# A change to a kernel

A Trainium2 kernel in raw Bass. Each change is traced through the code before it is run; then its result is given, and at the end why.

## The inputs

From the reference program:

~~~python
kernel_name = 'mk_hybrid_d1_jaxref_r4_621779'
_drawn_inputs = setup_inputs
def setup_inputs(seed: int=0):
    np.random.seed(seed)
    _w = jnp.asarray
    def _L0_attn_a_setup():
        import jax, jax.numpy as jnp
        import numpy as np
        NUM_HEADS = 16
        HIDDEN = 256
        HEAD_DIM = HIDDEN // NUM_HEADS
        GROUP_SIZE = 64
        def _attention(q, k, v, head_dim):
            scores = jnp.einsum('bghqd,bghkd->bghqk', q, k) / head_dim ** 0.5
            w = jax.nn.softmax(scores, axis=-1)
            return jnp.einsum('bghqk,bghkd->bghqd', w, v)
        key = jax.random.key(seed)
        k1, k2, k3 = jax.random.split(key, 3)
        hidden_states = jax.random.normal(k1, (2, 2048, HIDDEN), dtype=jnp.float32)
        w_qkv = jax.random.normal(k2, (3 * HIDDEN, HIDDEN), dtype=jnp.float32) * 0.02
        b_qkv = jax.random.normal(k3, (3 * HIDDEN,), dtype=jnp.float32) * 0.02
        return {'hidden_states': hidden_states, 'w_qkv': w_qkv, 'b_qkv': b_qkv}
    _L0_attn_a_in = _L0_attn_a_setup()
    def _L0_attn_b_setup():
        import jax, jax.numpy as jnp
        import numpy as np
        HIDDEN = 256
        HEADS = 16
        BATCH = 2
        SEQ = 512
        key = jax.random.key(seed)
        k1, k2, k3 = jax.random.split(key, 3)
        x = jax.random.normal(k1, (BATCH, SEQ, HIDDEN), dtype=jnp.float32)
        w_qkv = jax.random.normal(k2, (3 * HIDDEN, HIDDEN), dtype=jnp.float32)
        w_o = jax.random.normal(k3, (HIDDEN, HIDDEN), dtype=jnp.float32)
        return {'x': x, 'w_qkv': w_qkv, 'w_o': w_o}
    _L0_attn_b_in = _L0_attn_b_setup()
    def _L0_ffn_setup():
        import jax, jax.numpy as jnp
        import numpy as np
        key = jax.random.key(seed)
        k1, k2, k3, k4 = jax.random.split(key, 4)
        B, T, M = (4, 512, 256)
        E, F = (16, 1024)
        x = jax.random.normal(k1, (B, T, M), dtype=jnp.float32) * 0.02
        Wg = jax.random.normal(k2, (M, E), dtype=jnp.float32) * 0.02
        w1 = jax.random.normal(k3, (E, M, F), dtype=jnp.float32) * 0.02
        w2 = jax.random.normal(k4, (E, F, M), dtype=jnp.float32) * 0.02
        return {'x': x, 'Wg': Wg, 'w1': w1, 'w2': w2}
    _L0_ffn_in = _L0_ffn_setup()
    _d = {'L0_attn_a_hidden_states': _L0_attn_a_in['hidden_states'], 'L0_attn_a_w_qkv': _L0_attn_a_in['w_qkv'], 'L0_attn_a_b_qkv': _L0_attn_a_in['b_qkv'], 'L0_attn_b_w_qkv': _L0_attn_b_in['w_qkv'], 'L0_attn_b_w_o': _L0_attn_b_in['w_o'], 'L0_ffn_Wg': _L0_ffn_in['Wg'], 'L0_ffn_w1': _L0_ffn_in['w1'], 'L0_ffn_w2': _L0_ffn_in['w2']}
    _x0 = _d['L0_attn_a_hidden_states']
    _d['L0_attn_a_hidden_states'] = jax.random.normal(jax.random.fold_in(jax.random.key(seed), 1), (16, 1024, 256), dtype=_x0.dtype)
    del _x0
    return _d
def setup_inputs(seed=0):
    import zlib
    import numpy as np
    out = dict(_drawn_inputs(seed))
    spreads = {}
    factors = {}
    for name, (base, spread) in spreads.items():
        noise = np.random.default_rng([zlib.crc32(name.encode()), seed]).standard_normal(out[name].shape)
        drawn = base * np.exp(spread * noise) if base else spread * noise
        out[name] = jnp.asarray(drawn.astype(out[name].dtype))
    for name, factor in factors.items():
        out[name] = (out[name] * factor).astype(out[name].dtype)
    return out
~~~

## The kernel

This version passes the check below. Parts that the changes do not touch are left out, as marked.

~~~python
from contextlib import ExitStack
import concourse.bass as bass
from concourse import mybir
ALU = mybir.AluOpType
ACT = mybir.ActivationFunctionType
AX_X = mybir.AxisListType.X
F32 = mybir.dt.float32
F32R = mybir.dt.float32r
BF16 = mybir.dt.bfloat16
U32 = mybir.dt.uint32
EPS = 1e-5
def tools(nc, ctx, stage):
    own = []
    def sb(name, shape, dt):
        return ctx.enter_context(nc.sbuf_tensor(f"{stage}_{name}", shape, dt))
    def ps(name, shape):
        return ctx.enter_context(nc.psum_tensor(f"{stage}_{name}", shape, F32))
    def sem(name):
        own.append(nc.alloc_semaphore(f"{stage}_{name}"))
        return own[-1]
# ... lines 21 to 25 left out
def row(view, g):
    if isinstance(g, int):
        return view[g]
    letters = "a b c d e"[:2 * (len(view.shape) - 1) - 1]
    return view[bass.ds(g, 1)].rearrange(f"o {letters} -> (o {letters[0]}){letters[1:]}")
def after(eng, sem, value):
    if isinstance(value, int) and value <= 0:
        return
    eng.wait_ge(sem, value)
def groups(eng, n, body, apart=1):
# ... lines 36 to 45 left out
    def __init__(self, eng, sem, per, before=0):
        self.eng, self.sem, self.per, self.before, self.n = eng, sem, per, before, 0
# ... lines 48 to 56 left out
def three_pass(nc, out, operands, start=True, stop=True, **kw):
    last = None
    products = [p for a_hi, a_lo, b_hi, b_lo in operands for p in ((a_hi, b_hi), (a_hi, b_lo), (a_lo, b_hi))]
    for n, (a, b) in enumerate(products):
        last = nc.tensor.matmul(out, a, b, start=start and n == 0, stop=stop and n == len(products) - 1, **kw)
    return last
class Shared:
    def __init__(self, nc, ctx):
        self.ident = ctx.enter_context(nc.sbuf_tensor("ident", [128, 128], F32))
# ... lines 66 to 77 left out
    def settle(self, eng):
        eng.sem_inc(self.settled, 1)
def window_attention_stage(nc, T, x, wT, bias, att):
    N, D = x.shape
    G = 512
    NG = N // G
    H, HD, W = 16, 16, 32
# ... lines 85 to 87 left out
    with ExitStack() as ctx:
        sb, ps, sem = tools(nc, ctx, "a")
        X = [sb(f"x{s}", [128, 4, D], F32) for s in range(2)]
# ... lines 91 to 102 left out
        O = [sb(f"o{s}", [128, H, HD], F32) for s in range(2)]
# ... lines 104 to 110 left out
        w_hi = sb("w_hi", [128, 2, 3 * D], F32R)
        w_lo = sb("w_lo", [128, 2, 3 * D], F32R)
# ... lines 113 to 121 left out
        x_loaded, att_stored = [sem("x_loaded0"), sem("x_loaded1")], [sem("att_stored0"), sem("att_stored1")]
# ... lines 123 to 125 left out
        s_done, s_shifted, p_ready, pc_ready = sem("s_done"), sem("s_shifted"), sem("p_ready"), sem("pc_ready")
        pt_dve_ready, pt_act_ready = sem("pt_dve_ready"), sem("pt_act_ready")
        pv_done, oT_ready, turned = sem("pv_done"), sem("oT_ready"), sem("turned")
        o_ready, o_used, dve_seq, pool_seq = sem("o_ready"), sem("o_used"), sem("dve_seq"), sem("pool_seq")
# ... lines 130 to 182 left out
        def _(act):
# ... lines 184 to 205 left out
            def spread_keys(g, s, heads):
# ... lines 207 to 209 left out
                for h in range(*heads):
                    last = nc.scalar.activation(KBD[s][:, 0, :, h, :], KT[:, 0, :].rearrange("p (w k) -> p w k", w=NW), ACT.Copy,
                                                scale=head_mask[:, h:h + 1])
                if heads[1] == 8:
                    last.then_inc(first_keys_ready, 1)
            def exps(n, b):
                act.wait_ge(s_shifted, n + 1)
                nc.scalar.activation(PR[b][:], PR[b][:], ACT.Exp, scale=HD ** -0.5).then_inc(p_ready, 1)
# ... lines 218 to 234 left out
            def group(g, s, i):
                for t in range(4):
                    n = 4 * g + t
                    ahead = not last_ones(g, 1)
# ... lines 239 to 367 left out
        def _(pe):
# ... lines 369 to 376 left out
            def project(g, part):
# ... lines 378 to 384 left out
                else:
                    tok = slice(128 * (part - 4), 128 * (part - 4) + 128)
                    three_pass(nc, psQ[part % 2][:, 0:D], [(xhi[:, k, tok], xlo[:, k, tok], w_hi[:, k, 2 * D:], w_lo[:, k, 2 * D:])
                                                           for k in range(2)]).then_inc(proj_done, 1)
            def scores(g, s, t):
# ... lines 390 to 394 left out
                for c in range(2):
                    for w in range(4):
                        tok = slice(128 * t + 32 * w, 128 * t + 32 * w + 32)
# ... lines 398 to 400 left out
            def values(g, s, t):
                n = 4 * g + t
                if t == 0:
                    pe.wait_ge(proj_taken, 8 * g + 8)
                pe.wait_ge(pt_dve_ready, n + 1)
                pe.wait_ge(pt_act_ready, n + 1)
                after(pe, oT_ready, n)
                for c in range(4):
                    for h in range(4):
                        last = nc.tensor.matmul(psO[32 * h:32 * h + 32, c, :], VA[s][:, t, 4 * c + h, :], PT[t % 2][:, 4 * c + h, :],
                                                start=True, stop=True)
                last.then_inc(pv_done, 1)
# ... lines 413 to 452 left out
def routing_stage(nc, T, R, stage, x, Wg, table, att=None, x_out=None):
    N, D = x.shape
# ... lines 455 to 457 left out
    NG = N // G
# ... lines 459 to 464 left out
    with ExitStack() as ctx:
        sb, ps, sem = tools(nc, ctx, stage)
        X = [sb(f"x{s}", [128, TI, D], F32) for s in range(2)]
# ... lines 468 to 485 left out
        best = sb("best", [128, TI], F32)
# ... lines 487 to 490 left out
        first = sb("first", [128, TI], F32)
# ... lines 492 to 499 left out
        earlier = sb("earlier", [128, 128], BF16)
# ... lines 501 to 506 left out
        x_loaded = [sem(f"x_loaded{s}") for s in range(2)]
# ... lines 508 to 583 left out
        def _(dve):
# ... lines 585 to 587 left out
            def add_attention(g, s, i, t):
# ... lines 589 to 594 left out
                nc.vector.tensor_tensor(XO[s][:, t, :].rearrange("p (c d) -> p c d", d=16), X[s][:, t, :].rearrange("p (c d) -> p c d", d=16),
                                        A[s][:, :, t, :], ALU.add).then_inc(xo_ready, 1)
            def measure(g, s, i, t):
# ... lines 598 to 602 left out
                elif t == 0:
                    dve.wait_ge(x_loaded[s], 16 * (i + 1))
# ... lines 605 to 615 left out
            def normalise(g, s, i, t):
                if t == 0:
                    dve.wait_ge(rstd_ready, g + 1)
                    after(dve, xT_done, g - 1)
                last = nc.vector.tensor_scalar(XN[s][:, t, :], XO[s][:, t, :], mv[:, t, 0:1], rstd[:, t:t + 1], ALU.subtract, ALU.mult)
                if t == TI - 1:
                    last.then_inc(xn_ready, 1)
# ... lines 623 to 629 left out
            def group(g, s, i):
                ahead = next_is_there(g, 2)
# ... lines 632 to 642 left out
                nc.vector.tensor_tensor(below[:], psL[s][:], bc(mx), ALU.subtract).then_inc(below_ready, 1)
# ... lines 644 to 661 left out
                nc.vector.tensor_tensor(counted[1 - s][:], counted[s][:], count[:], ALU.add).then_inc(onehot_ready, 1)
# ... lines 663 to 666 left out
                nc.vector.reduce_sum(total[:], expd[:], AX_X).then_inc(total_ready, 1)
# ... lines 668 to 685 left out
                nc.vector.tensor_tensor(target_row[s][:], target[:], spot[:], ALU.add).then_inc(targets_ready, 1)
# ... lines 687 to 726 left out
def expert_stage(nc, T, R, stage, x, table, w1, w2):
    N = x.shape[0]
    E, D, F = w1.shape
# ... lines 730 to 732 left out
    NG = E * C // G
    NF = F // 128
    with ExitStack() as ctx:
        sb, ps, sem = tools(nc, ctx, stage)
        slots = sb("slots", [128, NG, TI, 2], U32)
        index = [sb(f"index{q}", [128, TI], U32) for q in range(4)]
# ... lines 739 to 755 left out
        Y = [sb(f"y{s}", [128, TI, D], F32) for s in range(2)]
        psT = ps("psT", [128, 2, 512])
        psH = [ps(f"psH{s}", [128, 512]) for s in range(2)]
        psE = [ps(f"psE{s}", [128, 4, D]) for s in range(2)]
# ... lines 760 to 765 left out
        h_used, y_ready, cleared = sem("h_used"), sem("y_ready"), sem("cleared")
        block = ctx.enter_context(nc.Block())
        def load_weights(sp, e):
            sp.dma_start(w1_raw[:], row(w1.rearrange("e (k p) f -> e p k f", p=128), e)).then_inc(w_loaded, 16)
            sp.dma_start(w2_raw[:], row(w2.rearrange("e (f p) d -> e p f d", p=128), e)).then_inc(w_loaded, 16)
# ... lines 771 to 790 left out
        def _(pool):
# ... lines 792 to 804 left out
            def scatter(g, s, q):
                pool.wait_ge(y_ready, g + 1)
# ... lines 807 to 822 left out
        def _(act):
# ... lines 824 to 826 left out
            def split_x_hi(g, s):
                act.wait_ge(xT_done, g + 1)
                after(act, h_done, NF * (g - 1))
                nc.scalar.activation(xhi[s][:], psT[:, :, 0:G], ACT.Copy).then_inc(hi_ready, 1)
            def split_w_hi(s, e, c):
# ... lines 832 to 835 left out
                nc.scalar.activation(quarter(hi[s], part), quarter(raw, part), ACT.Copy).then_inc(hi_written, 1)
# ... lines 837 to 855 left out
        def _(dve):
# ... lines 857 to 871 left out
            def normalise(g, q):
                dve.wait_ge(std_ready, g + 1)
                nc.vector.reciprocal(rstd[:], std[:]).then_inc(rstd_ready, 1)
                dve.wait_ge(rstd_ready, g + 1)
                after(dve, xT_done, g)
                for t in range(TI):
                    last = nc.vector.tensor_scalar(XN[:, t, :], XG[q][:, t, :], mv[:, t, 0:1], rstd[:, t:t + 1], ALU.subtract, ALU.mult)
                last.then_inc(xn_ready, 1)
            def split_x_lo(g, s):
                dve.wait_ge(hi_ready, g + 1)
                nc.vector.tensor_tensor(xlo[s][:], psT[:, :, 0:G], xhi[s][:].bitcast(F32), ALU.subtract).then_inc(lo_ready, 1)
            def split_w_lo(s, e, c):
                dve.wait_ge(hi_written, 4 * e + c + 1)
                raw, hi, lo, part = QUARTERS[c]
                nc.vector.tensor_tensor(quarter(lo[s], part), quarter(raw, part), quarter(hi[s], part).bitcast(F32),
                                        ALU.subtract).then_inc(w_ready, 1)
            def add_outputs(g, s, e, q):
# ... lines 889 to 893 left out
                last.then_inc(y_ready, 1)
# ... lines 895 to 907 left out
            def group(g, s, e, ws, q, turn):
                for f in range(NF):
                    dve.wait_ge(h_hi_ready, NF * g + f + 1)
                    nc.vector.scalar_tensor_tensor(out=h_lo[f % 2][:], in0=psH[f % 2][:, 0:G], scalar=0.0,
                                                   in1=h_hi[f % 2][:].bitcast(F32), op0=ALU.max, op1=ALU.subtract).then_inc(h_lo_ready, 1)
# ... lines 913 to 931 left out
        def _(pe):
# ... lines 933 to 948 left out
            def down(g, s, e, ws, f):
# ... lines 950 to 954 left out
                for t in range(TI):
                    tok = slice(128 * t, 128 * t + 128)
# ... lines 957 to 971 left out
def projection_stage(nc, T, stage, x, wT, qk, v):
    N, D = x.shape
    G = 512
    NG = N // G
    H, HD = 16, 16
# ... lines 977 to 979 left out
    with ExitStack() as ctx:
        sb, ps, sem = tools(nc, ctx, stage)
        X = [sb(f"x{s}", [128, 4, D], F32) for s in range(2)]
# ... lines 983 to 993 left out
        w_hi = sb("w_hi", [128, 2, 3 * D], F32R)
        w_lo = sb("w_lo", [128, 2, 3 * D], F32R)
# ... lines 996 to 999 left out
        x_loaded, qkv_stored = [sem(f"x_loaded{s}") for s in range(2)], [sem(f"qkv_stored{s}") for s in range(2)]
# ... lines 1001 to 1008 left out
        def _(sp):
            sp.dma_start(w_raw[:], wT.rearrange("(k p) n -> p k n", p=128)).then_inc(w_loaded, 16)
            for g in range(2):
                sp.dma_start(X[g][:], xg_[g]).then_inc(x_loaded[g], 16)
            def store_qkv(g, s, i):
                half = slice(G * s, G * s + G)
                sp.wait_ge(qk_lo_ready, 4 * g + 4)
                for part in range(2):
                    cs = slice(2 * part, 2 * part + 2)
                    for r, buf in ((2 * part, QKH), (2 * part + 1, QKL)):
                        sp.dma_start(row(qkb, i)[r, :, half].rearrange("(c p) n -> p c n", p=128), buf[s][:, cs, :].bitcast(F32)).then_inc(qkv_stored[s], 16)
                sp.wait_ge(v_ready, 2 * g + 2)
                sp.dma_start(row(vb, i)[:, :, 4 * s:4 * s + 4, :], VA[s][:]).then_inc(qkv_stored[s], 16)
            def group(g, s, i):
                if next_is_there(g, 2):
                    sp.wait_ge(xn_ready, g + 1)
                    sp.dma_start(X[s][:], row(xg_, g + 2)).then_inc(x_loaded[s], 16)
# ... lines 1026 to 1039 left out
        def _(act):
# ... lines 1041 to 1044 left out
            def split_hi(g, s):
                act.wait_ge(xT_done, g + 1)
                after(act, v_done, 2 * g - 2)
                nc.scalar.activation(xhi[s][:], psT[:], ACT.Copy).then_inc(hi_ready, 1)
# ... lines 1049 to 1051 left out
            def group(g, s, i):
                after(act, qkv_stored[s], 80 * i)
                for c in range(4):
                    act.wait_ge(qk_done, 4 * g + c + 1)
                    nc.scalar.activation(QKH[s][:, c, :], psQ[c % 2][:], ACT.Copy, scale=D ** -0.5).then_inc(qk_hi_ready, 1)
                    if c == 2 and next_is_there(g):
                        split_hi(g + 1, 1 - s)
                for c in range(2):
                    act.wait_ge(v_done, 2 * g + c + 1)
                    nc.scalar.activation(VA[s][:, :, 2 * c:2 * c + 2, 0:HD].rearrange("p h t d -> p t h d"),
                                         psV[c][:].rearrange("p t (h d) -> p t h d", h=H), ACT.Copy, scale=D ** -0.5).then_inc(v_ready, 1)
# ... lines 1063 to 1066 left out
        def _(dve):
            dve.wait_ge(w_loaded, 16)
            nc.vector.tensor_copy(w_hi[:], w_raw[:]).then_inc(w_hi_ready, 1)
            dve.wait_ge(w_hi_ready, 1)
            nc.vector.tensor_tensor(w_lo[:], w_raw[:], w_hi[:].bitcast(F32), ALU.subtract).then_inc(w_ready, 1)
            def measure(g, s, i):
                dve.wait_ge(x_loaded[s], 16 * (i + 1))
# ... lines 1074 to 1083 left out
            def normalise(g, s):
                dve.wait_ge(std_ready, g + 1)
                nc.vector.reciprocal(rstd[:], std[:]).then_inc(rstd_ready, 1)
                dve.wait_ge(rstd_ready, g + 1)
                after(dve, xT_done, g - 1)
                for t in range(4):
                    last = nc.vector.tensor_scalar(XN[s][:, t, :], X[s][:, t, :], mv[:, t, 0:1], rstd[:, t:t + 1],
                                                   ALU.subtract, ALU.mult)
                last.then_inc(xn_ready, 1)
            def split_lo(g, s):
                dve.wait_ge(hi_ready, g + 1)
                nc.vector.tensor_tensor(xlo[s][:], psT[:], xhi[s][:].bitcast(F32), ALU.subtract).then_inc(lo_ready, 1)
# ... lines 1096 to 1102 left out
            def group(g, s, i):
                for c in range(4):
                    dve.wait_ge(qk_hi_ready, 4 * g + c + 1)
                    nc.vector.scalar_tensor_tensor(out=QKL[s][:, c, :], in0=psQ[c % 2][:], scalar=D ** -0.5,
                                                   in1=QKH[s][:, c, :].bitcast(F32), op0=ALU.mult, op1=ALU.subtract).then_inc(qk_lo_ready, 1)
# ... lines 1108 to 1118 left out
        def _(pe):
# ... lines 1120 to 1128 left out
            def group(g, s, i):
                pe.wait_ge(lo_ready, g + 1)
                for c in range(4):
                    after(pe, qk_lo_ready, 4 * g + c - 1)
                    three_pass(nc, psQ[c % 2][:], [(w_hi[:, k, 128 * c:128 * c + 128], w_lo[:, k, 128 * c:128 * c + 128],
# ... lines 1134 to 1136 left out
                for c in range(2):
                    after(pe, v_ready, 2 * g + c - 1)
                    for t in range(2):
                        tok = slice(256 * c + 128 * t, 256 * c + 128 * t + 128)
                        last = three_pass(nc, psV[c][:, t, :], [(xhi[s][:, k, tok], xlo[s][:, k, tok], w_hi[:, k, 2 * D:], w_lo[:, k, 2 * D:])
                                                                for k in range(2)])
                    last.then_inc(v_done, 1)
            groups(pe, NG, group)
def attention_stage(nc, T, stage, x, qk, v, woT, out):
    N, D = x.shape
    S = 1024
    B = N // S
    H, HD = 16, 16
    PB = H // 2
    NP = B * PB
    KC = S // 128
# ... lines 1153 to 1160 stand in the diff
        sb, ps, sem = tools(nc, ctx, stage)
        Q = [sb(f"q{j}", [128, S], F32R) for j in range(4)]
        K = [sb(f"k{j}", [128, S], F32R) for j in range(4)]
        V = [sb(f"v{j}", [128, 2, KC, 32], F32) for j in range(4)]
        P = sb("p", [128, 4 * KC, 512], F32)
        best = [sb(f"best{s}", [128, 2, 2, KC], F32) for s in range(2)]
        mx = [sb(f"mx{s}", [128, 2 * KC], F32) for s in range(2)]
        nm = [sb(f"nm{s}", [2 * KC, 128], F32) for s in range(2)]
        nm_hi = [sb(f"nm_hi{s}", [2 * KC, 128], F32R) for s in range(2)]
        nm_lo = [sb(f"nm_lo{s}", [2 * KC, 128], F32R) for s in range(2)]
# ... lines 1171 to 1181 stand in the diff
        psM = [ps(f"psM{s}", [128, 2, 512]) for s in range(2)]
        psE = ps("psE", [128, 3, 512])
        psO = ps("psO", [128, 512])
# ... lines 1185 to 1191 stand in the diff
        oT_ready, t_done, o_ready, rden_ready = sem("oT_ready"), sem("t_done"), sem("o_ready"), sem("rden_ready")
        xo_done, xo_taken, xo_hi_ready, xo_lo_ready = sem("xo_done"), sem("xo_taken"), sem("xo_hi_ready"), sem("xo_lo_ready")
# ... lines 1194 to 1205 stand in the diff
            return isinstance(p, int) and p <= 0
        def batches(eng, pair):
# ... lines 1208 to 1225 stand in the diff
                for a in range(2):
                    r = 64 * a
                    sp.dma_start(Q[j][r:r + 32, :].bitcast(F32), row(qkp, pp)[a, 0:2]).then_inc(qkv_loaded[j], 16)
                    sp.dma_start(Q[j][r + 32:r + 48, :].bitcast(F32), row(qkp, pp)[a, 0]).then_inc(qkv_loaded[j], 16)
                    sp.dma_start(K[j][r:r + 16, :].bitcast(F32), row(qkp, pp)[a, 2]).then_inc(qkv_loaded[j], 16)
                    sp.dma_start(K[j][r + 16:r + 48, :].bitcast(F32), row(qkp, pp)[a, 2:4]).then_inc(qkv_loaded[j], 16)
                sp.dma_start(V[j][:], row(vp, pp)).then_inc(qkv_loaded[j], 16)
            def load_max(pp, j):
                sp.wait_ge(nm_lo_ready, pp + 1)
                for a in range(2):
# ... lines 1236 to 1254 stand in the diff
                    after(sp, e_done, pp * NG)
                    T.settle(sp)
                    after(sp, pv_done, pp * KC)
                    T.settle(sp)
# ... lines 1259 to 1270 stand in the diff
                for a in range(2):
                    last = nc.gpsimd.memset(K[j][64 * a + 32:64 * a + 64, :].bitcast(F32), 1.0)
            last.then_inc(ones_ready, 1)
            def split_max(p, j, turn_before):
                s = j % 2
                pool.wait_ge(nm_ready, p + 1)
                after(pool, max_loaded[(j + 2) % 4], turn_before * 64)
                T.settle(pool)
# ... lines 1279 to 1315 stand in the diff
            nc.scalar.activation(w_hi[:], w_raw[:], ACT.Copy).then_inc(w_hi_ready, 1)
            def take_max(p, j):
                act.wait_ge(mT_done, p + 1)
                after(act, nm_lo_ready, p - 1)
                nc.scalar.activation(nm[j % 2][:], psE[0:2 * KC, 2, 0:128], ACT.Copy, scale=-1.0).then_inc(nm_ready, 1)
            def exps(pp, g):
                u, n = GROUPS[g]
                act.wait_ge(e_done, NG * pp + g + 1)
                if (u + n - 1) % 4 < n:
                    after(act, pv_done, KC * (pp - 1) + (u + n - 1) // 4 + 1)
                src = psE[:, 0:2, :] if n == 2 else psE[:, 2:3, :]
                nc.scalar.activation(P[:, u:u + n, :], src, ACT.Exp, scale=HD ** -0.5).then_inc(p_ready, 1)
            def take_values(p):
# ... lines 1329 to 1375 stand in the diff
                                            best[j % 2][:, 1].rearrange("p a q -> p (a q)"), ALU.max).then_inc(mx_ready, 1)
            def normalise(p, pb, b):
                dve.wait_ge(t_done, p + 1)
# ... lines 1379 to 1399 stand in the diff
        def _(pe):
            def scores_by_query(mp, j, turn, qt, h):
                if qt == 0 and h == 0:
                    pe.wait_ge(qkv_loaded[j], (turn + 1) * 144)
                after(pe, m_taken, 16 * mp + 2 * qt + h - 1)
                for a in range(2):
                    r = slice(64 * a, 64 * a + QROW)
                    last = nc.tensor.matmul(psM[h][:, a, :], Q[j][r, 128 * qt:128 * qt + 128], K[j][r, 512 * h:512 * h + 512],
                                            start=True, stop=True)
                last.then_inc(m_done, 1)
            def max_rows(p, j):
                pe.wait_ge(mx_ready, p + 1)
                nc.tensor.transpose(psE[0:2 * KC, 2, 0:128], mx[j % 2][:], T.ident[:]).then_inc(mT_done, 1)
            def scores_by_key(pp, j, turn, g):
                u0, n = GROUPS[g]
                if g == 0:
                    pe.wait_ge(max_loaded[j], (turn + 1) * 64)
                after(pe, p_ready, NG * pp + (g - 1 if g >= 2 else (0 if g == 0 else -1)))
                for u in range(u0, u0 + n):
                    kc, half, a = u // 4, u // 2 % 2, u % 2
                    r = slice(64 * a, 64 * a + MROW)
                    last = nc.tensor.matmul(psE[:, u - u0 if n == 2 else 2, :], K[j][r, 128 * kc:128 * kc + 128],
                                            Q[j][r, 512 * half:512 * half + 512], start=True, stop=True)
                last.then_inc(e_done, 1)
            def values(pp, j, kc):
                pe.wait_ge(p_ready, NG * pp + HOLDS[4 * kc + 3] + 1)
                if kc == 0:
                    after(pe, o_ready, pp)
                for a in range(2):
                    for q in range(4):
                        last = nc.tensor.matmul(psO[32 * q:32 * q + 32, 256 * a:256 * a + 256], V[j][:, a, kc, :],
                                                P[:, 4 * kc + 2 * (q // 2) + a, 256 * (q % 2):256 * (q % 2) + 256],
                                                start=kc == 0 and a == 0, stop=kc == KC - 1, skip_group_check=True)
                last.then_inc(pv_done, 1)
            def turn_values(p):
                pe.wait_ge(oT_ready, p + 1)
# ... lines 1436 to 1505 stand in the diff
    NH = N // S * H
    def scratch(name, shape, dt=F32):
        return nc.dram_tensor(f"scratch_{name}", shape, dt, kind="Internal").ap()
    att, x1 = scratch("att", [N, D]), scratch("x1", [N, D])
    qk, v = scratch("qk", [4, NH, 16, S]), scratch("v", [NH, 128, S // 128, 32])
    with ExitStack() as ctx:
        T = Shared(nc, ctx)
        R = Router(nc, ctx, N)
        table = scratch("table", [R.E * R.C, 2], U32)
        window_attention_stage(nc, T, x, wqkv_aT, bqkv_a, att)
        routing_stage(nc, T, R, "r1", x, wg, table, att, x1)
        expert_stage(nc, T, R, "e1", x1, table, w1, w2)
        projection_stage(nc, T, "cp", x1, wqkv_bT, qk, v)
# ... lines 1519 to 1543 left out
~~~

## The check

Each version is built for the chip and then run in the instruction-level simulator with its race detector on. The run must end, and the outputs must be finite and agree with the reference within bounds. A version can fail by a data race, a semaphore race, a deadlock, NaN or inf, wrong values, a read of memory that it has not written, or a refusal by the build. The simulator fills memory that was never written with NaN and refuses most reads of bytes that still belong to an earlier tile. The race detector takes semaphore waits and drains, with what follows from them, as order. Queue order serves between TensorE's matmuls and transposes, except in the row-tile case below; on another engine it does not order a compute instruction's write after an earlier compute instruction's read, whatever the distance. It also counts as data races, when nothing orders them, two engines on one PSUM bank and 32-partition quadrant, reads included; two matmuls from different row tiles of one tiling mode into one bank and quadrant; and two Pool instructions in which different Q7 cores both read or both write the same 16 partitions, the cores being counted from each operand's start partition. A wait on an engine's compute instruction covers its earlier compute instructions. Most reads of SBUF or PSUM bytes last written under another tensor's name are refused, padding included.

## Change 1, to the kernel above

~~~diff
--- before.py
+++ after.py
@@ -1153,8 +1153,8 @@
     QROW, MROW = 48, 50
     NG = 21
     OUT_SCALE = S / float(S - 1) ** 0.5 * S ** -0.5 * D ** -0.5
-    xb = x.rearrange("(b q c p) d -> b c p q d", q=4, c=2, p=128)
-    ob = out.rearrange("(b q c p) d -> b c p q d", q=4, c=2, p=128)
+    xb = x.rearrange("(b q c p) d -> b c q p d", q=4, c=2, p=128)
+    ob = out.rearrange("(b q c p) d -> b c q p d", q=4, c=2, p=128)
     qkp = qk.rearrange("r (u x) d n -> u x r d n", x=2)
     vp = v.rearrange("(u x) p k w -> u p x k w", x=2)
     with ExitStack() as ctx:
@@ -1171,11 +1171,11 @@
         OT = sb("oT", [128, 512], F32)
         rden = sb("rden", [128, 2, KC], F32)
         O = sb("o", [128, KC, D], F32)
-        oT = sb("ofT", [128, 2, S], F32)
+        oT = [sb(f"ofT{s}", [128, 256], F32) for s in range(2)]
         oT_hi = sb("oT_hi", [128, 2, S], F32R)
         oT_lo = sb("oT_lo", [128, 2, S], F32R)
-        X = sb("x", [128, KC, D], F32)
-        Y = sb("y", [128, KC, D], F32)
+        X = [sb(f"x{r}", [128, D], F32) for r in range(4)]
+        Y = [sb(f"y{r}", [128, D], F32) for r in range(4)]
         w_raw = sb("w_raw", [128, 2, D], F32)
         w_hi = sb("w_hi", [128, 2, D], F32R)
         w_lo = sb("w_lo", [128, 2, D], F32R)
@@ -1185,7 +1185,8 @@
         w_loaded, w_hi_ready, w_ready, ones_ready = sem("w_loaded"), sem("w_hi_ready"), sem("w_ready"), sem("ones_ready")
         qkv_loaded = [sem(f"qkv_loaded{j}") for j in range(4)]
         max_loaded = [sem(f"max_loaded{j}") for j in range(4)]
-        x_loaded, y_stored = sem("x_loaded"), sem("y_stored")
+        x_loaded = [sem(f"x_loaded{r}") for r in range(4)]
+        y_stored = [sem(f"y_stored{r}") for r in range(4)]
         m_done, m_taken, mx_ready, mT_done = sem("m_done"), sem("m_taken"), sem("mx_ready"), sem("mT_done")
         nm_ready, nm_hi_ready, nm_lo_ready = sem("nm_ready"), sem("nm_hi_ready"), sem("nm_lo_ready")
         e_done, p_ready, pv_done = sem("e_done"), sem("p_ready"), sem("pv_done")
@@ -1194,12 +1195,9 @@
         wo_done, y_scaled, y_ready = sem("wo_done"), sem("y_scaled"), sem("y_ready")
         block = ctx.enter_context(nc.Block())
         GROUPS = [(3 * g // 2, 2) if g % 2 == 0 else ((3 * g + 1) // 2, 1) for g in range(NG)]
-        STEPS = [[g for g in range(NG) if 4 * i <= GROUPS[g][0] < 4 * i + 4] for i in range(KC)]
         HOLDS = [next(g for g in range(NG) if GROUPS[g][0] + GROUPS[g][1] > u) for u in range(4 * KC)]
-        MAX_AT = 15
-        XO_AT = [13, 15, 17, 19]
-        VALUES_AT = [7, 9, 10, 12, 14, 15, 17, 19]
-        WO_AT, WO_PAIR = 7, 2
+        LEAD = 6
+        OUT_AT, MAX_AT, VALUES_AT, NORM_AT = 9, 13, 4, 5
         def there(p, end=NP):
             return not (isinstance(p, int) and p >= end)
         def first(p):
@@ -1208,18 +1206,24 @@
             def batch(b):
                 for pb in range(PB):
                     pair(b * PB + pb, pb, b)
-            batch(0)
-            if B > 2:
-                with eng.Fori(1, B - 1) as b:
+            for b in range(min(2, B - 1)):
+                batch(b)
+            if B > 3:
+                with eng.Fori(2, B - 1) as b:
                     batch(b)
-            if B > 1:
-                batch(B - 1)
+            batch(B - 1)
         def ahead(pp, pb, i):
-            return (pp + 1, (pb + 1) % 4, i + 4) if i < 4 else (pp + 2, (pb + 2) % 4, i - 4)
+            return (pp + 1, (pb + 1) % 4, i + LEAD) if i < KC - LEAD else (pp + 2, (pb + 2) % 4, i + LEAD - KC)
         def turn_of(pp, pb, b, n):
             return b * 2 + (pb + n) // 4
-        def xo_unit(n):
-            return slice(512 * (n // 2), 512 * (n // 2) + 512), n % 2
+        def turned_unit(pp, pb):
+            return pp - 4, (pb + 4) % 8 // 4, pb % 4
+        def out_unit(pp, pb, b):
+            return pp - 9, (b - 1, pb - 1) if pb > 0 else (b - 2, PB - 1)
+        def has_turned(pp):
+            return not (isinstance(pp, int) and pp < 4)
+        def has_out(pp):
+            return not (isinstance(pp, int) and pp < 9)
         @block.sync
         def _(sp):
             def load_pair(pp, j):
@@ -1236,19 +1240,22 @@
                     r = 64 * a + QROW
                     sp.dma_start(Q[j][r:r + 1, :].bitcast(F32), nm_hi[j % 2][KC * a:KC * a + KC, :].bitcast(F32)).then_inc(max_loaded[j], 16)
                     sp.dma_start(Q[j][r + 1:r + 2, :].bitcast(F32), nm_lo[j % 2][KC * a:KC * a + KC, :].bitcast(F32)).then_inc(max_loaded[j], 16)
-            def store_out(b):
-                sp.wait_ge(y_ready, 4 * b + 4)
+            def load_x(b, n):
+                sp.dma_start(X[n % 4][:], row(xb, b)[n // 4, n % 4]).then_inc(x_loaded[n % 4], 16)
+            def store_out(u, b, n):
+                sp.wait_ge(y_ready, u + 1)
                 T.settle(sp)
-                for c in range(2):
-                    sp.dma_start(row(ob, b)[c], Y[:, 4 * c:4 * c + 4, :]).then_inc(y_stored, 16)
-            def load_x(b):
-                for c in range(2):
-                    sp.dma_start(X[:, 4 * c:4 * c + 4, :], row(xb, b)[c]).then_inc(x_loaded, 16)
+                sp.dma_start(row(ob, b)[n // 4, n % 4], Y[n % 4][:]).then_inc(y_stored[n % 4], 16)
+                if n < 4:
+                    load_x(b, n + 4)
+                elif there(b + 1, B):
+                    load_x(b + 1, n - 4)
             sp.wait_ge(ones_ready, 1)
             for p in range(3):
                 load_pair(p, p)
             sp.dma_start(w_raw[:], woT.rearrange("(k p) n -> p k n", p=128)).then_inc(w_loaded, 16)
-            load_x(0)
+            for n in range(4):
+                load_x(0, n)
             load_max(0, 0)
             def pair(pp, pb, b):
                 if there(pp + 3):
@@ -1259,12 +1266,15 @@
                     load_pair(pp + 3, (pb + 3) % 4)
                 if there(pp + 1):
                     load_max(pp + 1, (pb + 1) % 4)
-                if pb == 6 and not first(b):
-                    store_out(b - 1)
-                    load_x(b)
+                if has_out(pp):
+                    u, (ub, n) = out_unit(pp, pb, b)
+                    store_out(u, ub, n)
             batches(sp, pair)
-            store_out(B - 1)
-            sp.wait_ge(y_stored, 32 * B)
+            store_out(NP - 9, B - 2, PB - 1)
+            for n in range(PB):
+                store_out(PB * B - PB + n, B - 1, n)
+            for r in range(4):
+                sp.wait_ge(y_stored[r], 32 * B)
         @block.gpsimd
         def _(pool):
             for j in range(4):
@@ -1279,37 +1289,38 @@
                 nc.gpsimd.tensor_copy(nm_hi[s][:], nm[s][:]).then_inc(nm_hi_ready, 1)
                 pool.wait_ge(nm_hi_ready, p + 1)
                 nc.gpsimd.tensor_tensor(nm_lo[s][:], nm[s][:], nm_hi[s][:].bitcast(F32), ALU.subtract).then_inc(nm_lo_ready, 1)
-            def split_out(b, n):
-                span, k = xo_unit(n)
-                pool.wait_ge(xo_taken, 4 * b + n + 1)
-                after(pool, wo_done, 4 * b)
+            def split_out(u, slot, k, m, b):
+                span = slice(256 * m, 256 * m + 256)
+                pool.wait_ge(xo_taken, u + 1)
                 T.settle(pool)
-                nc.gpsimd.tensor_copy(oT_hi[:, k, span], oT[:, k, span]).then_inc(xo_hi_ready, 1)
-                pool.wait_ge(xo_hi_ready, 4 * b + n + 1)
-                nc.gpsimd.tensor_tensor(oT_lo[:, k, span], oT[:, k, span], oT_hi[:, k, span].bitcast(F32), ALU.subtract).then_inc(xo_lo_ready, 1)
-            def add_x(b, n):
-                pool.wait_ge(y_scaled, 4 * b + n + 1)
-                if n == 0:
-                    pool.wait_ge(x_loaded, 32 * b + 32)
-                rows = slice(2 * n, 2 * n + 2)
-                nc.gpsimd.tensor_tensor(Y[:, rows, :], Y[:, rows, :], X[:, rows, :], ALU.add).then_inc(y_ready, 1)
+                after(pool, wo_done, PB * (b - 1) + 2 * m + 2)
+                T.settle(pool)
+                nc.gpsimd.tensor_copy(oT_hi[:, k, span], oT[slot][:]).then_inc(xo_hi_ready, 1)
+                pool.wait_ge(xo_hi_ready, u + 1)
+                T.settle(pool)
+                nc.gpsimd.tensor_tensor(oT_lo[:, k, span], oT[slot][:], oT_hi[:, k, span].bitcast(F32), ALU.subtract).then_inc(xo_lo_ready, 1)
+            def add_x(u, b, n):
+                pool.wait_ge(x_loaded[n % 4], 16 * (2 * b + n // 4) + 16)
+                T.settle(pool)
+                pool.wait_ge(y_scaled, u + 1)
+                T.settle(pool)
+                nc.gpsimd.tensor_tensor(Y[n % 4][:], Y[n % 4][:], X[n % 4][:], ALU.add).then_inc(y_ready, 1)
             split_max(0, 0, 0)
             def pair(pp, pb, b):
-                late = not first(b)
-                if late and WO_PAIR <= pb < WO_PAIR + 4:
-                    add_x(b - 1, pb - WO_PAIR)
-                if late and pb == 0:
-                    split_out(b - 1, 0)
+                if has_out(pp):
+                    u, (ub, n) = out_unit(pp, pb, b)
+                    add_x(u, ub, n)
                 if there(pp + 1):
                     split_max(pp + 1, (pb + 1) % 4, turn_of(pp, pb, b, -1) + 1 if not first(pp) else 0)
-                if late and pb == 0:
-                    for n in range(1, 4):
-                        split_out(b - 1, n)
+                if has_turned(pp):
+                    u, k, m = turned_unit(pp, pb)
+                    split_out(u, pb % 2, k, m, b if pb >= 4 else b - 1)
             batches(pool, pair)
-            for n in range(4):
-                split_out(B - 1, n)
-            for n in range(4):
-                add_x(B - 1, n)
+            for m in range(4):
+                split_out(NP - 4 + m, m % 2, 1, m, B - 1)
+            add_x(NP - 9, B - 2, PB - 1)
+            for n in range(PB):
+                add_x(PB * B - PB + n, B - 1, n)
         @block.scalar
         def _(act):
             act.wait_ge(w_loaded, 16)
@@ -1329,47 +1340,42 @@
                 act.wait_ge(pv_done, KC * p + KC)
                 after(act, t_done, p)
                 nc.scalar.activation(OT[:], psO[:], ACT.Copy).then_inc(oT_ready, 1)
-            def take_out(b, n):
-                span, k = xo_unit(n)
-                act.wait_ge(xo_done, 4 * b + n + 1)
-                if n == 0:
-                    after(act, xo_lo_ready, 4 * b)
-                nc.scalar.activation(oT[:, k, span], psE[:, 2, :], ACT.Copy).then_inc(xo_taken, 1)
-            def scale_y(b, n):
-                act.wait_ge(wo_done, 4 * b + n + 1)
-                if n == 0:
-                    after(act, y_stored, 32 * b)
-                nc.scalar.activation(Y[:, 2 * n:2 * n + 2, :], psE[:, 2, :].rearrange("p (t d) -> p t d", t=2), ACT.Copy,
-                                     scale=OUT_SCALE).then_inc(y_scaled, 1)
+            def take_out(u, slot, bank):
+                act.wait_ge(xo_done, u + 1)
+                after(act, xo_lo_ready, u - 1)
+                nc.scalar.activation(oT[slot][:], bank[:, 128:384], ACT.Copy).then_inc(xo_taken, 1)
+            def scale_y(u, b, n, bank):
+                act.wait_ge(wo_done, u + 1)
+                after(act, y_stored[n % 4], 16 * (2 * b + n // 4))
+                nc.scalar.activation(Y[n % 4][:], bank[:, 0:256], ACT.Copy, scale=OUT_SCALE).then_inc(y_scaled, 1)
             take_max(0, 0)
             def pair(pp, pb, b):
-                late = not first(b)
-                for i in range(KC):
-                    for g in STEPS[i]:
-                        if late and g == WO_AT and WO_PAIR <= pb < WO_PAIR + 4:
-                            scale_y(b - 1, pb - WO_PAIR)
-                        if g == MAX_AT and there(pp + 1):
-                            take_max(pp + 1, (pb + 1) % 4)
-                        if late and pb == 0 and g in XO_AT:
-                            take_out(b - 1, XO_AT.index(g))
-                        exps(pp, g)
-                    if i == 1 and not first(pp):
+                for g in range(NG):
+                    if g == VALUES_AT and not first(pp):
                         take_values(pp - 1)
+                    if g == OUT_AT and has_out(pp):
+                        u, (ub, n) = out_unit(pp, pb, b)
+                        scale_y(u, ub, n, psE[:, 2, :])
+                    if g == MAX_AT and there(pp + 1):
+                        take_max(pp + 1, (pb + 1) % 4)
+                    if g == MAX_AT and has_turned(pp):
+                        take_out(pp - 4, pb % 2, psE[:, 2, :])
+                    exps(pp, g)
             batches(act, pair)
             take_values(NP - 1)
-            for n in range(4):
-                take_out(B - 1, n)
-            for n in range(4):
-                scale_y(B - 1, n)
+            for m in range(4):
+                take_out(NP - 4 + m, m % 2, psM[m // 2][:, m % 2, :])
+            scale_y(NP - 9, B - 2, PB - 1, psE[:, 0, :])
+            for n in range(PB):
+                scale_y(PB * B - PB + n, B - 1, n, psE[:, (n + 1) % 3, :])
         @block.vector
         def _(dve):
             dve.wait_ge(w_hi_ready, 1)
             nc.vector.tensor_tensor(w_lo[:], w_raw[:], w_hi[:].bitcast(F32), ALU.subtract).then_inc(w_ready, 1)
-            def maximum(mp, j, qt):
-                for h in range(2):
-                    dve.wait_ge(m_done, 16 * mp + 2 * qt + h + 1)
-                    nc.vector.reduce_max(best[j % 2][:, h, :, qt], psM[h][:], AX_X).then_inc(m_taken, 1)
-                if qt == KC - 1:
+            def maximum(mp, j, qt, h):
+                dve.wait_ge(m_done, 16 * mp + 2 * qt + h + 1)
+                nc.vector.reduce_max(best[j % 2][:, h, :, qt], psM[h][:], AX_X).then_inc(m_taken, 1)
+                if qt == KC - 1 and h == 1:
                     dve.wait_ge(m_taken, 16 * mp + 16)
                     after(dve, mT_done, mp - 1)
                     nc.vector.tensor_tensor(mx[j % 2][:], best[j % 2][:, 0].rearrange("p a q -> p (a q)"),
@@ -1379,21 +1385,20 @@
                 tv = psO[:].rearrange("p (a t w) -> p a t w", a=2, t=KC)
                 nc.vector.reciprocal(rden[:], tv[:, :, :, HD]).then_inc(rden_ready, 1)
                 dve.wait_ge(rden_ready, p + 1)
-                if pb == 0:
-                    after(dve, xo_taken, 4 * b)
+                if pb % 4 == 0:
+                    after(dve, xo_taken, PB * b + pb - 4)
                 nc.vector.tensor_tensor(O[:, :, 32 * pb:32 * pb + 32].rearrange("p t (a d) -> p a t d", a=2), tv[:, :, :, 0:HD],
                                         rden[:].unsqueeze(3).broadcast_to([128, 2, KC, HD]), ALU.mult).then_inc(o_ready, 1)
-            for qt in range(KC):
-                maximum(0, 0, qt)
-            for qt in range(4):
-                maximum(1, 1, qt)
+            for m in range(2 * (KC + LEAD)):
+                maximum(m // 16, m // 16, m % 16 // 2, m % 2)
             def pair(pp, pb, b):
                 for i in range(KC):
                     mp, j, qt = ahead(pp, pb, i)
-                    if there(mp):
-                        maximum(mp, j, qt)
-                    if i == 2 and not first(pp):
-                        normalise(pp - 1, (pb - 1) % PB, b if pb > 0 else b - 1)
+                    for h in range(2):
+                        if there(mp):
+                            maximum(mp, j, qt, h)
+                        if 2 * i + h == NORM_AT and not first(pp):
+                            normalise(pp - 1, (pb - 1) % PB, b if pb > 0 else b - 1)
             batches(dve, pair)
             normalise(NP - 1, PB - 1, B - 1)
         @block.tensor
@@ -1436,70 +1441,73 @@
                 for c in range(4):
                     last = nc.tensor.transpose(psO[:, 128 * c:128 * c + 128], OT[:, 128 * c:128 * c + 128], T.ident[:])
                 last.then_inc(t_done, 1)
-            def turn_out(b, n):
-                k = n % 2
-                if n == 0:
-                    pe.wait_ge(o_ready, PB * b + PB)
-                for t in range(4):
-                    last = nc.tensor.transpose(psE[:, 2, 128 * t:128 * t + 128], O[:, 4 * (n // 2) + t, 128 * k:128 * k + 128], T.ident[:])
+            def turn_out(k, m, needed, bank):
+                pe.wait_ge(o_ready, needed)
+                for t in range(2):
+                    last = nc.tensor.transpose(bank[:, 128 + 128 * t:256 + 128 * t], O[:, 2 * m + t, 128 * k:128 * k + 128], T.ident[:])
                 last.then_inc(xo_done, 1)
-            def project_out(b, n):
-                pe.wait_ge(xo_lo_ready, 4 * b + 2 * (n // 2) + 2)
-                for t in range(2):
-                    tok = slice(256 * n + 128 * t, 256 * n + 128 * t + 128)
-                    last = three_pass(nc, psE[:, 2, 256 * t:256 * t + 256],
-                                      [(oT_hi[:, k, tok], oT_lo[:, k, tok], w_hi[:, k, :], w_lo[:, k, :]) for k in range(2)])
-                last.then_inc(wo_done, 1)
-            for qt in range(KC):
-                for h in range(2):
-                    scores_by_query(0, 0, 0, qt, h)
-            for qt in range(4):
-                for h in range(2):
-                    scores_by_query(1, 1, 0, qt, h)
-                if qt == 1:
+            def project_out(b, n, bank):
+                pe.wait_ge(xo_lo_ready, PB * b + 5 + n // 2)
+                tok = slice(128 * n, 128 * n + 128)
+                three_pass(nc, bank[:, 0:256], [(oT_hi[:, k, tok], oT_lo[:, k, tok], w_hi[:, k, :], w_lo[:, k, :])
+                                                for k in range(2)]).then_inc(wo_done, 1)
+            for m in range(2 * (KC + LEAD)):
+                scores_by_query(m // 16, m // 16, 0, m % 16 // 2, m % 2)
+                if m == 20:
                     max_rows(0, 0)
             pe.wait_ge(w_ready, 1)
             pe.wait_ge(nm_ready, 1)
             def pair(pp, pb, b):
-                late = not first(b)
-                for i in range(KC):
-                    mp, mj, qt = ahead(pp, pb, i)
-                    for h in range(2):
-                        if there(mp):
-                            scores_by_query(mp, mj, turn_of(pp, pb, b, 1 if i < 4 else 2), qt, h)
-                        for g in STEPS[i][:1] if h == 0 else STEPS[i][1:]:
-                            if late and g == WO_AT and WO_PAIR <= pb < WO_PAIR + 4:
-                                pe.wait_ge(p_ready, NG * pp + g - 1)
-                                project_out(b - 1, pb - WO_PAIR)
-                                pe.wait_ge(y_scaled, 4 * (b - 1) + pb - WO_PAIR + 1)
-                            if g == MAX_AT and there(pp + 1):
-                                pe.wait_ge(p_ready, NG * pp + g - 1)
-                                max_rows(pp + 1, (pb + 1) % 4)
-                                pe.wait_ge(nm_ready, pp + 2)
-                            if late and pb == 0 and g in XO_AT:
-                                pe.wait_ge(p_ready, NG * pp + g - 1)
-                                turn_out(b - 1, XO_AT.index(g))
-                                pe.wait_ge(xo_taken, 4 * (b - 1) + XO_AT.index(g) + 1)
-                            scores_by_key(pp, pb % 4, turn_of(pp, pb, b, 0), g)
-                        if 2 * i + h in VALUES_AT:
-                            values(pp, pb % 4, VALUES_AT.index(2 * i + h))
-                        if 16 + 2 * i + h in VALUES_AT and not first(pp):
-                            values(pp - 1, (pb - 1) % 4, VALUES_AT.index(16 + 2 * i + h))
-                        if i == 2 and h == 1 and not first(pp):
-                            turn_values(pp - 1)
+                def query(m):
+                    mp, mj, qt = ahead(pp, pb, m // 2)
+                    if there(mp):
+                        scores_by_query(mp, mj, turn_of(pp, pb, b, 1 if m // 2 < KC - LEAD else 2), qt, m % 2)
+                def key(g):
+                    if g == OUT_AT and has_out(pp):
+                        pe.wait_ge(y_scaled, pp - 8)
+                    if g == MAX_AT and there(pp + 1):
+                        pe.wait_ge(nm_ready, pp + 2)
+                    if g == MAX_AT and has_turned(pp):
+                        pe.wait_ge(xo_taken, pp - 3)
+                    scores_by_key(pp, pb % 4, turn_of(pp, pb, b, 0), g)
+                def last_values(kc):
+                    if not first(pp):
+                        values(pp - 1, (pb - 1) % 4, kc)
+                def output():
+                    if has_out(pp):
+                        pe.wait_ge(p_ready, NG * pp + OUT_AT - 1)
+                        u, (ub, n) = out_unit(pp, pb, b)
+                        project_out(ub, n, psE[:, 2, :])
+                def turns():
+                    pe.wait_ge(p_ready, NG * pp + MAX_AT - 1)
+                    if there(pp + 1):
+                        max_rows(pp + 1, (pb + 1) % 4)
+                    if has_turned(pp):
+                        u, k, m = turned_unit(pp, pb)
+                        turn_out(k, m, PB * b + 4 if pb >= 4 else PB * b, psE[:, 2, :])
+                key(0), query(0), key(1), last_values(6)
+                key(2), query(1), key(3), last_values(7)
+                query(2), key(4), key(5), query(3), key(6), query(4), key(7)
+                if not first(pp):
+                    turn_values(pp - 1)
+                query(5), key(8), output(), query(6), query(7), key(9), key(10), values(pp, pb % 4, 0)
+                key(11), query(8), key(12), query(9), turns(), values(pp, pb % 4, 1)
+                query(10), key(13), key(14), values(pp, pb % 4, 2)
+                query(11), key(15), query(12), key(16), values(pp, pb % 4, 3)
+                key(17), query(13), key(18), values(pp, pb % 4, 4)
+                key(19), query(14), key(20), query(15), values(pp, pb % 4, 5)
             batches(pe, pair)
             for kc in range(6, KC):
                 values(NP - 1, (NP - 1) % 4, kc)
             turn_values(NP - 1)
+            pe.wait_ge(m_taken, 16 * NP)
             pe.wait_ge(p_ready, NG * NP)
-            for n in range(4):
-                after(pe, xo_taken, 4 * (B - 1) + n)
-                turn_out(B - 1, n)
-            for n in range(4):
-                if n == 0:
-                    pe.wait_ge(xo_taken, 4 * B)
-                after(pe, y_scaled, 4 * (B - 1) + n)
-                project_out(B - 1, n)
+            for m in range(4):
+                turn_out(1, m, NP, psM[m // 2][:, m % 2, :])
+            project_out(B - 2, PB - 1, psE[:, 0, :])
+            for n in range(PB):
+                pe.wait_ge(y_scaled, max(0, PB * B - PB + n - 2))
+                project_out(B - 1, n, psE[:, (n + 1) % 3, :])
 def hybrid_kernel(nc, x, wqkv_aT, bqkv_a, wqkv_bT, woT, wg, w1, w2, out):
     N, D = x.shape
     H, S = 16, 1024
~~~

### Trace

1. Hunks in diff order.
 - `xb`, `ob` are rearranged to `b c q p d`.
 - `oT` becomes two [128,256] slots; `X`, `Y` become four [128,D] slots each.
 - `x_loaded`, `y_stored` become four semaphores each.
 - `STEPS`, `XO_AT` and `WO_AT` go. `LEAD = 6` and `OUT_AT, MAX_AT, VALUES_AT, NORM_AT = 9, 13, 4, 5` come in.
 - `batches` unrolls batches 0 and 1, loops 2..14, then runs 15. `turned_unit`, `out_unit`, `has_turned` and `has_out` are new.
 - SP: `load_x`, `store_out` work per unit, with a new tail.
 - Pool: `split_out`, `add_x` work per unit.
 - ACT: `take_out`, `scale_y` take a bank; the order inside a pair is new.
 - DVE: `maximum` works per half, and the `xo_taken` wait comes every fourth pair.
 - PE: `turn_out` writes columns 128:384 of a bank and `project_out` columns 0:256; the pair order is explicit, `turns()` is new, and the tail uses psM and psE banks.

2. Layout and space. The old tile index was 4c+q for token 256q+128c+p. Now unit n reads `[n // 4, n % 4]`, so c=n//4 and q=n%4, the same tokens. `oT` falls from 8 KiB to 2 KiB per partition, and `X` and `Y` from 8 to 4 KiB each, so space shrinks. Six semaphores are added; the total is not printed.

3. Unit arithmetic. B=16, PB=8, NP=128. At pp=9 (b=1, pb=1), `out_unit` gives u=0, (0,0). At pp=16 (b=2, pb=0) it gives u=7, (0,7). At pp=127 it gives u=118, and the tails continue with 119=(14,7) and then 120..127. `turned_unit` gives pp=4: u=0,k=0,m=0; pp=8: u=4,k=1,m=0; pp=127: u=123. Units 124..127 are in the tail. Nothing is missed or doubled.

4. Is O overwritten before it is turned? Pair 8 writes columns 0:32 after `after(dve, xo_taken, PB * b + pb - 4)` = 4, which covers units 0..3, all of k=0. Pair 12 waits for 8, which covers units 4..7, all of k=1. In the other direction, `turn_out` waits `o_ready` 8b+4 or 8b, exactly the pairs whose columns it reads. Closed.

5. oT slots. `take_out` waits `xo_lo_ready` ≥ u-1, so unit u-2, the last user of that slot, is split. `project_out` waits `PB * b + 5 + n // 2`; for (0,0) that is 5, so units 0 and 4 are split. `split_out` waits `wo_done` ≥ 8(b-1)+2m+2 before overwriting the span, so units 2m and 2m+1 of the previous batch are projected.

6. Can that wait deadlock? In pair 15, Pool splits u=11 (m=3) and waits `wo_done` 8, which `output()` in pair 16 supplies. Pool ran `split_max(16)` before it, so SP can load the maxima for pair 16. PE reaches `output()` there with `xo_lo_ready` ≥ 8 already met by unit 7. In the tail, unit 123 waits `wo_done` 120, and PE issues `project_out(14, 7)` after four `turn_out`s that wait only on `o_ready`. No cycle.

7. X and Y slots. `scale_y` waits `16 * (2 * b + n // 4)` on its slot, which equals the prior stores. `add_x` waits one load more; (0,4) needs 32, and `store_out` of (0,0) issues that load after `y_ready`, when the old X has been read. SP's final `32 * B` per slot matches two stores per batch.

8. The other order in a pair. `query(5)` precedes `values(pp, ..., 0)`. DVE normalises after half-maximum 5, once `turn_values` has raised `t_done`, so `o_ready` ≥ pp is reachable. `take_values` sits before exps(4), while `last_values(7)` is issued before `key(4)`; `key(6)` needs exps(4), which is then reachable. Closed.

9. Bank 2 of psE at `output()`. Odd groups use bank 2. PE waits `p_ready` ≥ NG*pp+8, so exps(7), the last reader of bank 2, is done. `project_out` is the only writer until `key(9)`, which waits `y_scaled` pp-8 = u+1. ACT reads only after `wo_done`. Closed.

10. Bank 2 at `turns()`. `pe.wait_ge(p_ready, NG * pp + MAX_AT - 1)` makes exps(11) complete. Then PE issues `max_rows`, which writes `psE[0:2 * KC, 2, 0:128]` and raises `mT_done`. Directly after it, `turn_out` writes `bank[:, 128 + 128 * t:256 + 128 * t]` with bank = `psE[:, 2, :]`. Columns 0:128 and 128:384 are disjoint bytes, but they are one 2 KiB bank, and partitions 0:16 lie in quadrant 0, which the transposes also write. What does ACT do between them? At g==13 it runs `take_max(pp + 1)`: `act.wait_ge(mT_done, p + 1)`, then `nc.scalar.activation(nm[j % 2][:], psE[0:2 * KC, 2, 0:128], ...)`.

11. Is that ACT read ordered against the two transposes? With pp=4, PE's max_rows(5) raises `mT_done` to 6, and ACT may then read bank 2, quadrant 0. PE's next wait is `pe.wait_ge(o_ready, 4)`, since b=0 and pb=4. DVE raises `o_ready` to 4 when it normalises pair 3, after half-maximum 5 of pair 4. That does not follow from ACT's `take_max(5)`. PE's wait on `nm_ready` pp+2 stands in `key`, at g==13, after `turns()`. In the other direction, `take_max` waits only on `mT_done`, raised by the transpose before `turn_out`, and on `nm_lo_ready` p-1=4. A wait covers earlier PE instructions, never later ones. Neither side waits for the other.

12. The old code had `max_rows`, then `pe.wait_ge(nm_ready, pp + 2)`, and only then `turn_out`. The regrouping moved that wait behind both writers. The Trainium skill's PSUM page says collisions go by bank and quadrant, whatever the bytes, and tells authors to guard by bank; a TensorE write against a ScalarE read raises the error. The check counts the same pair as a data race. It recurs in every pair from 4 to 126.

13. Remaining places. The tail's `turn_out` calls use four separate psM banks after `m_taken` 16*NP. The tail's projections start on psE bank 0 and rotate over (n+1)%3. Unit 120+n waits `y_scaled` 118+n, so n=2 reuses bank 0 after unit 119 is scaled, and n=3 reuses bank 1 after unit 120. No conflict is found there.

14. Weighing. Counts, tokens and slots agree, and no cycle was found. The one fault is `take_max`'s ACT read of psE bank 2, partitions 0:16, unordered with `turn_out`'s transposes into the same bank and quadrant. It is first met in pair 4 and follows from missing order, not from an unlucky schedule. The bytes are disjoint, so values alone would look right; the forecast is a data race in the form of a PSUM bank conflict.

Verdict before the run: it fails with a data race (chance of passing: 4 in 100).

### Result

The version failed with a data race.

~~~text
PsumBankConflict: PSUM bank conflict (core 0): Activation READ(at_psE) and the earlier PE WRITE(at_psE) both use PSUM bank 6, partitions 0-31, and nothing orders them: the earlier instruction is PE instruction #13888 and engine Activation is only synchronized with PE instructions through #13886.
Prior Instruction I-16039 :  PE Matmult out=[dt.float32@at_psE_set+1280:[[1536, 128], [1, 128]]] in=[dt.float32@ident_set:[[128, 128], [1, 128]], dt.float32@at_o_set+256:[[2048, 128], [1, 128]]] start_tensor_calc=True stop_tensor_calc=True is_transpose=True tile_size=(128, 128) tile_position=(0, 0)  update:S[at_xo_done]++1
Current Instruction I-11298 : ACT Activation wait:S[at_nm_lo_ready]>=4 out=[dt.float32@at_nm1_set:[[128, 16], [1, 128]]] in=[dt.float32@at_psE_set+1024:[[1536, 16], [1, 128]], 0, -1, 0] func=ActivationFunctionType.Copy  update:S[at_nm_ready]++1
~~~

## Trying a fix

Steps 10 to 12 found this. The Activation is `take_max(5)`, with `nm_lo_ready` at 4 and output nm1. Its `mT_done` wait covers PE through #13886; #13888 is `turn_out`'s t=1 transpose, at offset 1280, column 256 of bank 2. The transposes must come under that wait.

~~~diff
--- before.py
+++ after.py
@@ -1481,9 +1481,9 @@
                 def turns():
                     pe.wait_ge(p_ready, NG * pp + MAX_AT - 1)
-                    if there(pp + 1):
-                        max_rows(pp + 1, (pb + 1) % 4)
                     if has_turned(pp):
                         u, k, m = turned_unit(pp, pb)
                         turn_out(k, m, PB * b + 4 if pb >= 4 else PB * b, psE[:, 2, :])
+                    if there(pp + 1):
+                        max_rows(pp + 1, (pb + 1) % 4)
                 key(0), query(0), key(1), last_values(6)
                 key(2), query(1), key(3), last_values(7)
~~~

With `turn_out` first, `mT_done` rises after all three transposes, so `take_max` reads a bank that PE has finished writing. `take_out` follows it on ACT, and `key(13)` still waits for `nm_ready` and `xo_taken`. No count changes. The `o_ready` wait now precedes `max_rows`, but DVE reaches it after `turn_values` and `query(5)`, both issued earlier, so no cycle appears. The main risk is a second fault hidden elsewhere in the rewritten loops or tail. Chance of passing: 86 in 100.

The patched version passed the check.

The run confirms that with `turn_out` issued before `max_rows` the version passes; the patched version was not run on a chip. The patch cures the fault: `take_max` now waits for an increment raised after both turn transposes. It adds no wait. It gives up a little freedom, since from pair 4 on `max_rows` stands behind the turn transposes. The `o_ready` wait before it holds nothing back, because `values(pp, pb % 4, 0)`, issued earlier in the pair, has already waited for `o_ready` of at least that count. No other printed place needs mending.

## Why change 1 failed

The rule that decides the case is in the check and on the Trainium skill's PSUM page: order between engines is owed per bank and 32-partition quadrant, even for disjoint bytes. Before the change, at `g == 15`, `pe.wait_ge(nm_ready, pp + 2)` stood between `max_rows` and `turn_out`.

A chip would be exposed too (not run): the PSUM page reports `PSUM_COLLISION` for a TensorE write against a ScalarE read, with mostly wrong data for the reader.

The trace in hindsight. The forecast of a PSUM bank conflict was right. Steps 10 and 11 decided it, and they hold: the first found the shared bank and quadrant, the second that neither engine waits for the other.

Step 12's account of the old order holds at `g == 15`, where one pair in a batch had both calls.

Step 14's remark that values alone would look right does not carry over to a chip, where a colliding read mostly gets wrong data even at disjoint columns.

Step 2 left the semaphore total open; the build settles that the space and the semaphores suffice. The closings in steps 4 to 9 and 13 agree with the pass of the patched version, which changes only the order of the two calls.

To carry over. When PE writes and the copies out of one PSUM bank are regrouped, check each PE write against each ScalarE or VectorE access to the same bank and quadrant, even where the columns are disjoint. Each such pair needs order one way or the other: the access waits for the write, as in the patch, or the write waits for the access, as before the change.
